# A change to a kernel

A Trainium2 kernel in Tile for eight cores. Each change is traced through the code before it is run; then its result is given, and at the end why.

## The inputs

From the reference program:

~~~python
kernel_name = 'mk_macaron_d1_jaxref_r8_1f7e15'
_drawn_inputs = setup_float32
def setup_float32(seed: int=0):
    np.random.seed(seed)
    _w = jnp.asarray
    def _L0_attn_setup():
        import jax, jax.numpy as jnp
        import numpy as np
        from math import log2, floor
        HEADS = 16
        DIM_HEAD = 64
        SCALE = DIM_HEAD ** (-0.5)
        def _get_slopes(heads):
            def pow2_slopes(n):
                start = 2 ** (-2 ** (-(log2(n) - 3)))
                return [start * start ** i for i in range(n)]
            if log2(heads).is_integer():
                return pow2_slopes(heads)
            c = 2 ** floor(log2(heads))
            return pow2_slopes(c) + pow2_slopes(2 * c)[0::2][:heads - c]
        key = jax.random.key(0)
        k1, k2, k3 = jax.random.split(key, 3)
        b, n, dim = (2, 256, 128)
        inner = HEADS * DIM_HEAD
        x = jax.random.normal(k1, (b, n, dim), dtype=jnp.float32)
        w_qkv = jax.random.normal(k2, (dim, 3 * inner), dtype=jnp.float32) * dim ** (-0.5)
        w_out = jax.random.normal(k3, (inner, dim), dtype=jnp.float32) * inner ** (-0.5)
        b_out = jnp.zeros((dim,), dtype=jnp.float32)
        return {'x': x, 'w_qkv': w_qkv, 'w_out': w_out, 'b_out': b_out}
    _L0_attn_in = _L0_attn_setup()
    def _L0_ffn_setup():
        import jax, jax.numpy as jnp
        import numpy as np
        import math
        BETA = 0.9
        THRESHOLD = 1.0
        NUM_STEPS = 5
        ALPHA = 2.0
        @jax.custom_vjp
        def spike_fn(u):
            return (u > 0).astype(u.dtype)
        def _spike_fwd(u):
            return (spike_fn(u), u)
        def _spike_bwd(u, g):
            s = jnp.pi / 2.0 * ALPHA * u
            return (g * (ALPHA / 2.0) / (1.0 + s * s),)
        spike_fn.defvjp(_spike_fwd, _spike_bwd)
        key = jax.random.key(0)
        k1, k2, k3 = jax.random.split(key, 3)
        n_embd = 128
        x = jax.random.normal(k1, (4, 256, n_embd), dtype=jnp.float32)
        W_fc = jax.random.normal(k2, (4 * n_embd, n_embd), dtype=jnp.float32) / math.sqrt(n_embd)
        W_proj = jax.random.normal(k3, (n_embd, 4 * n_embd), dtype=jnp.float32) / math.sqrt(4 * n_embd)
        return {'x': x, 'W_fc': W_fc, 'W_proj': W_proj}
    _L0_ffn_in = _L0_ffn_setup()
    _d = {'L0_attn_x': _L0_attn_in['x'], 'L0_attn_w_qkv': _L0_attn_in['w_qkv'], 'L0_attn_w_out': _L0_attn_in['w_out'], 'L0_attn_b_out': _L0_attn_in['b_out'], 'L0_ffn_W_fc': _L0_ffn_in['W_fc'], 'L0_ffn_W_proj': _L0_ffn_in['W_proj']}
    _x0 = _d['L0_attn_x']
    _d['L0_attn_x'] = jax.random.normal(jax.random.fold_in(jax.random.key(0), 1), (16, 512, 128), dtype=_x0.dtype)
    del _x0
    return _d
def setup_float32(seed=0):
    import zlib
    import numpy as np
    out = dict(_drawn_inputs(seed))
    spreads = {'L0_attn_b_out': (0.0, 0.1)}
    factors = {}
    for name, (base, spread) in spreads.items():
        noise = np.random.default_rng([zlib.crc32(name.encode()), seed]).standard_normal(out[name].shape)
        drawn = base * np.exp(spread * noise) if base else spread * noise
        out[name] = jnp.asarray(drawn.astype(out[name].dtype))
    for name, factor in factors.items():
        out[name] = (out[name] * factor).astype(out[name].dtype)
    return out
def setup_inputs():
    return {k: jnp.asarray(v).astype(jnp.bfloat16) for k, v in setup_float32(0).items()}
~~~

## The kernel

This version passes the check below.

~~~python
import math
import numpy as np
import ml_dtypes
import concourse.bass as bass
import concourse.tile as tile
from concourse import mybir
BF = mybir.dt.bfloat16
F32 = mybir.dt.float32
OP = mybir.AluOpType
ACTF = mybir.ActivationFunctionType
NCORES = 8
H = 16
DH = 64
D = 128
NTOK = 512
EPS = 1e-5
VW = 66
HV = 4
def input_shard_spec():
    return {"L0_attn_x": (("core_a", "core_b", "hbm"), None, None)}
def _slopes():
    start = 2.0 ** (-(2.0 ** -(math.log2(H) - 3)))
    return [start * start**i for i in range(H)]
def _spikes(y):
    mem, cnt, reset = 0.0, 0, 0.0
    for _ in range(5):
        reset = 1.0 if mem > 1.0 else 0.0
        mem = 0.9 * mem + y - reset
        cnt += 1 if mem > 1.0 else 0
    return cnt
def _lif_thresholds():
    ts = []
    for k in range(1, 6):
        lo, hi = 0.0, 3.0
        for _ in range(80):
            mid = 0.5 * (lo + hi)
            if _spikes(mid) >= k:
                hi = mid
            else:
                lo = mid
        ts.append(hi)
    return ts
def _alibi_weights():
    sl = np.array(_slopes())
    w = np.zeros((128, 4, H))
    jl = np.arange(128)[:, None]
    for jb in range(4):
        w[:, jb, :HV] = np.exp(sl[None, :HV] * (jl - 127) + 40.0)
        w[:, jb, HV:] = np.exp(sl[None, HV:] * (jb * 128 + jl - 511) + 40.0)
    return w
def kernel(tc, ins, outs):
    nc = tc.nc
    x, wqkv, wout = ins["L0_attn_x"], ins["L0_attn_w_qkv"], ins["L0_attn_w_out"]
    bout, wfc, wproj = ins["L0_attn_b_out"], ins["L0_ffn_W_fc"], ins["L0_ffn_W_proj"]
    out = outs[0]
    thr = _lif_thresholds()
    sl = _slopes()
    aw = _alibi_weights()
    ident_d = nc.inline_tensor(np.eye(128).astype(ml_dtypes.bfloat16), name="ident_c")
    aw_d = nc.inline_tensor(aw.reshape(128, 64).astype(np.float32), name="alibi_c")
    dec = np.zeros((128, 3, HV, VW))
    for d in range(3):
        for h in range(HV):
            dec[:, d, h, :] = np.exp(-128.0 * (d + 1) * sl[h])
    dec_d = nc.inline_tensor(dec.reshape(128, -1).astype(ml_dtypes.bfloat16), name="decay_c")
    with (
        tc.sbuf_pool(name="const", bufs=1) as cp,
        tc.sbuf_pool(name="big", bufs=1) as bp,
        tc.sbuf_pool(name="work", bufs=2) as wp,
        tc.sbuf_pool(name="pp", bufs=3) as ppool,
        tc.psum_pool(name="ps_s", bufs=2) as ps_s,
        tc.psum_pool(name="ps_o", bufs=2) as ps_o,
        tc.psum_pool(name="ps_m", bufs=2) as ps_m,
    ):
        xs = bp.tile([128, 2, 4, D], BF, name="xs")
        for b in range(2):
            nc.sync.dma_start(out=xs[:, b], in_=x[b].rearrange("(k p) d -> p k d", p=128))
        ident = cp.tile([128, 128], BF, name="ident")
        nc.scalar.dma_start(out=ident[:], in_=ident_d[:, :])
        wfc_s = cp.tile([128, 4, D], BF, name="wfc_s")
        nc.scalar.dma_start(out=wfc_s[:], in_=wfc.rearrange("(k p) d -> p k d", p=128))
        wpj_s = cp.tile([128, 512], BF, name="wpj_s")
        nc.scalar.dma_start(out=wpj_s[:], in_=wproj[:, :])
        wqkv_s = cp.tile([128, 3072], BF, name="wqkv_s")
        for i in range(3):
            nc.sync.dma_start(out=wqkv_s[:, i * 1024:(i + 1) * 1024], in_=wqkv[:, i * 1024:(i + 1) * 1024])
        alibi = cp.tile([128, 4, H], F32, name="alibi")
        nc.scalar.dma_start(out=alibi[:].rearrange("p a b -> p (a b)"), in_=aw_d[:, :])
        decay = cp.tile([128, 3, HV, VW], BF, name="decay")
        nc.scalar.dma_start(out=decay[:].rearrange("p a b c -> p (a b c)"), in_=dec_d[:, :])
        wout_s = cp.tile([128, 8, D], BF, name="wout_s")
        nc.sync.dma_start(out=wout_s[:], in_=wout.rearrange("(k p) d -> p k d", p=128))
        bias = cp.tile([128, D], BF, name="bias")
        nc.scalar.dma_start(out=bias[:], in_=bout[:].unsqueeze(0).broadcast_to([128, D]))
        mhalf = cp.tile([128, 2], F32, name="mhalf")
        nc.gpsimd.memset(mhalf[:], -0.5)
        wfcT = cp.tile([128, 4, 128], BF, name="wfcT")
        wpjT = cp.tile([128, 4, 128], BF, name="wpjT")
        for src, dst in ((wfc_s, wfcT), (wpj_s, wpjT)):
            pt = ps_m.tile([128, 4, 128], BF, name="mm")
            for k in range(4):
                sv = src[:, k] if src is wfc_s else src[:, k * 128:(k + 1) * 128]
                nc.tensor.transpose(pt[:, k], sv, ident[:])
            nc.vector.tensor_copy(out=dst[:], in_=pt[:])
        QT = [bp.tile([128, 8, NTOK], BF, name=f"QT{b}") for b in range(2)]
        KT = [bp.tile([128, 8, NTOK], BF, name=f"KT{b}") for b in range(2)]
        VA = [bp.tile([128, 4, H, VW], BF, name=f"VA{b}") for b in range(2)]
        VX = [[bp.tile([128, 3 - jb, HV, VW], BF, name=f"VX{b}_{jb}") for jb in range(3)] for b in range(2)]
        for b in range(2):
            nc.gpsimd.tensor_copy(out=VA[b][:, :, :, 64:65], in_=alibi[:].unsqueeze(3))
            nc.gpsimd.memset(VA[b][:, :, :, 65:66], 1.0)
        x1 = [bp.tile([128, 2, D], F32, name=f"x1_{u}") for u in range(4)]
        x2 = [bp.tile([128, 2, D], F32, name=f"x2_{u}") for u in range(4)]
        mine = bp.tile([128, 2, 4, D], BF, name="mine")
        every = bp.tile([128, 8, 2 * 4 * D], BF, name="every")
        def ln_T(u, src, tag):
            st = wp.tile([128, 2, 6], F32, name="st")
            mv = wp.tile([128, 2, 2], F32, name="mv")
            rs = wp.tile([128, 2], F32, name="rs")
            ve = wp.tile([128, 2], F32, name="ve")
            xn = wp.tile([128, 2, D], BF, name="xn")
            for k in range(2):
                nc.vector.bn_stats(out=st[:, k], in_=src[:, k])
                nc.vector.bn_aggr(out=mv[:, k], in_=st[:, k])
            nc.vector.tensor_scalar(out=ve[:], in0=mv[:, :, 1], scalar1=EPS, scalar2=None, op0=OP.add)
            nc.gpsimd.tensor_tensor(out=rs[:], in0=ve[:], in1=mhalf[:], op=OP.pow)
            for k in range(2):
                nc.vector.tensor_scalar(out=xn[:, k], in0=src[:, k], scalar1=mv[:, k, 0:1], scalar2=rs[:, k:k + 1],
                                        op0=OP.subtract, op1=OP.mult)
            pt = ps_m.tile([128, 2, 128], BF, name="mm")
            for k in range(2):
                nc.tensor.transpose(pt[:, k], xn[:, k], ident[:])
            xT = wp.tile([128, 256], BF, name="xT")
            nc.vector.tensor_copy(out=xT[:], in_=pt[:].rearrange("p a b -> p (a b)"))
            return xT
        def ffn(xT, resid, dst):
            hT = wp.tile([128, 4, 256], BF, name="hT")
            for g in range(2):
                hp = ps_m.tile([128, 2, 256], F32, name="mm")
                for k in range(2):
                    nc.tensor.matmul(hp[:, k], wfcT[:, 2 * g + k], xT[:], start=True, stop=True)
                hr = wp.tile([128, 2, 256], F32, name="hr")
                nc.scalar.activation(out=hr[:], in_=hp[:], func=ACTF.Relu)
                nc.vector.tensor_tensor(out=hT[:, 2 * g:2 * g + 2], in0=hr[:], in1=hp[:], op=OP.mult)
            yp = ps_m.tile([128, 2, D], F32, name="mm")
            for k in range(2):
                for f in range(4):
                    nc.tensor.matmul(yp[:, k], hT[:, f, k * 128:(k + 1) * 128], wpjT[:, f], start=f == 0, stop=f == 3)
            acc = wp.tile([128, 2, D], BF, name="acc")
            nc.vector.tensor_scalar(out=acc[:], in0=yp[:], scalar1=thr[0], scalar2=None, op0=OP.is_gt)
            for t in thr[1:]:
                nc.vector.scalar_tensor_tensor(out=acc[:], in0=yp[:], scalar=t, in1=acc[:], op0=OP.is_gt, op1=OP.add)
            nc.vector.scalar_tensor_tensor(out=dst, in0=acc[:], scalar=0.1, in1=resid, op0=OP.mult, op1=OP.add)
        def stage_a(u):
            b, half = u // 2, u % 2
            t0 = half * 256
            xu = xs[:, b, 2 * half:2 * half + 2]
            ffn(ln_T(u, xu, "a"), xu, x1[u][:])
            xT = ln_T(u, x1[u][:], "b")
            for g in range(4):
                for w0, dst in ((0, QT[b]), (1024, KT[b])):
                    pq = ps_m.tile([128, 2, 256], F32, name="mm")
                    for k in range(2):
                        p = 2 * g + k
                        nc.tensor.matmul(pq[:, k], wqkv_s[:, w0 + p * 128:w0 + (p + 1) * 128], xT[:], start=True, stop=True)
                    if w0 == 0:
                        nc.scalar.copy(out=dst[:, 2 * g:2 * g + 2, t0:t0 + 256], in_=pq[:])
                    else:
                        nc.vector.tensor_copy(out=dst[:, 2 * g:2 * g + 2, t0:t0 + 256], in_=pq[:])
            for k in range(2):
                jb = 2 * half + k
                for g in range(2):
                    pv = ps_m.tile([128, 8, DH], F32, name="mm")
                    nc.tensor.matmul(pv[:].rearrange("p a b -> p (a b)"), xT[:, k * 128:(k + 1) * 128],
                                     wqkv_s[:, 2048 + g * 512:2048 + (g + 1) * 512], start=True, stop=True)
                    nc.vector.tensor_tensor(out=VA[b][:, jb, 8 * g:8 * g + 8, 0:64], in0=pv[:],
                                            in1=alibi[:, jb, 8 * g:8 * g + 8].unsqueeze(2).broadcast_to([128, 8, DH]), op=OP.mult)
                for d in range(3 - jb):
                    nc.vector.tensor_tensor(out=VX[b][jb][:, d], in0=VA[b][:, jb, 0:HV, :], in1=decay[:, d], op=OP.mult)
        O = [bp.tile([128, 2, H, DH], BF, name=f"O{u}") for u in range(4)]
        def s_pair(u, p):
            b, half = u // 2, u % 2
            if half == 0:
                groups = [[(0, 0, 0, 256), (1, 256, 128, 256)]]
            else:
                groups = [[(3, 0, 384, 512), (0, 128, 256, 512)], [(2, 0, 256, 512), (1, 256, 256, 512)]]
            res = []
            for gi, grp in enumerate(groups):
                n = sum(i1 - i0 for _, _, i0, i1 in grp)
                sp = ps_s.tile([128, 2, 512], F32, name="S")
                for jb, c, i0, i1 in grp:
                    for e in range(2):
                        nc.tensor.matmul(sp[:, e, c:c + i1 - i0], KT[b][64 * e:64 * e + 64, p, jb * 128:(jb + 1) * 128],
                                         QT[b][64 * e:64 * e + 64, p, i0:i1], start=True, stop=True)
                pt = ppool.tile([128, 2, 512], BF, name=f"P{gi}")
                nc.scalar.activation(out=pt[:, :, 0:n], in_=sp[:, :, 0:n], func=ACTF.Exp, scale=DH ** -0.5)
                diags = [0, 256] if half == 0 else [0]
                for c in diags:
                    nc.gpsimd.affine_select(out=pt[:, :, c:c + 128], in_=pt[:, :, c:c + 128], pattern=[[0, 2], [1, 128]],
                                            compare_op=OP.is_ge, fill=0.0, base=0, channel_multiplier=-1)
                res.append(pt)
            return res
        def pcol(half, jb, ib):
            if half == 0:
                return (0, {(0, 0): 0, (0, 1): 128, (1, 1): 256}[(jb, ib)])
            return {(3, 3): (0, 0), (0, 2): (0, 128), (0, 3): (0, 256), (2, 2): (1, 0), (2, 3): (1, 128),
                    (1, 2): (1, 256), (1, 3): (1, 384)}[(jb, ib)]
        def av_pair(u, p, pts):
            b, half = u // 2, u % 2
            op = ps_o.tile([128, 2, 2, VW], F32, name="Op")
            for k in range(2):
                ib = 2 * half + k
                for e in range(2):
                    h = 2 * p + e
                    for jb in range(ib + 1):
                        gi, c = pcol(half, jb, ib)
                        d = ib - jb
                        rhs = VA[b][:, jb, h] if (h >= HV or d == 0) else VX[b][jb][:, d - 1, h]
                        nc.tensor.matmul(op[:, k, e], pts[gi][:, e, c:c + 128], rhs, start=jb == 0, stop=jb == ib)
            rc = wp.tile([128, 2, 2, 2], F32, name="rc")
            nc.vector.reciprocal(out=rc[:], in_=op[:, :, :, 64:66])
            nc.vector.tensor_tensor(out=O[u][:, :, 2 * p:2 * p + 2], in0=op[:, :, :, 0:64],
                                    in1=rc[:, :, :, 0:1].broadcast_to([128, 2, 2, DH]), op=OP.mult)
        def stage_b(u):
            prev = None
            for p in range(8):
                cur = s_pair(u, p)
                if prev is not None:
                    av_pair(u, p - 1, prev)
                prev = cur
            av_pair(u, 7, prev)
        def stage_c(u):
            b, half = u // 2, u % 2
            OT = wp.tile([128, 8, 256], BF, name="OT")
            for g in range(2):
                pt = ps_m.tile([128, 4, 2, 128], BF, name="mm")
                for q in range(4):
                    for k in range(2):
                        p = 4 * g + q
                        nc.tensor.transpose(pt[:, q, k], O[u][:, k, 2 * p:2 * p + 2].rearrange("p a b -> p (a b)"), ident[:])
                nc.vector.tensor_copy(out=OT[:, 4 * g:4 * g + 4], in_=pt[:].rearrange("p a b c -> p a (b c)"))
            xb = wp.tile([128, 2, D], F32, name="xb")
            nc.gpsimd.tensor_tensor(out=xb[:], in0=x1[u][:], in1=bias[:].unsqueeze(1).broadcast_to([128, 2, D]), op=OP.add)
            zp = ps_m.tile([128, 2, D], F32, name="mm")
            for k in range(2):
                for p in range(8):
                    nc.tensor.matmul(zp[:, k], OT[:, p, k * 128:(k + 1) * 128], wout_s[:, p], start=p == 0, stop=p == 7)
            nc.vector.tensor_tensor(out=x2[u][:], in0=zp[:], in1=xb[:], op=OP.add)
            ffn(ln_T(u, x2[u][:], "c"), x2[u][:], mine[:, b, 2 * half:2 * half + 2])
        stage_a(0)
        stage_a(1)
        stage_b(0)
        stage_a(2)
        stage_b(1)
        stage_c(0)
        stage_a(3)
        stage_b(2)
        stage_c(1)
        stage_b(3)
        stage_c(2)
        stage_c(3)
        from concourse.kernels.custom_comms.mesh import tile_mesh_allgather_device
        tile_mesh_allgather_device(tc, every[:], mine[:].rearrange("p a b c -> p (a b c)"), "R p f -> S p R f",
                                   replica_groups=[list(range(8))])
        for r in range(8):
            eng = nc.sync if r % 2 == 0 else nc.scalar
            eng.dma_start(out=out[2 * r:2 * r + 2].rearrange("b (k p) d -> p b k d", p=128),
                          in_=every[:, r].rearrange("p (b k d) -> p b k d", b=2, k=4))
~~~

## The check

Each version is built for the chip and then run in the instruction-level simulator with its race detector on. The run must end, and the outputs must be finite and agree with the reference within bounds. A version can fail by a data race, a semaphore race, a deadlock, NaN or inf, wrong values, a read of memory that it has not written, or a refusal by the build. The simulator fills memory that was never written with NaN and refuses most reads of bytes that still belong to an earlier tile. Tile gives a tile its slot at its first write; tiles of one tag take their slots in the order in which the code first writes them, while other ready work may be reordered; a deadlock over slots is found when the kernel is built.

## Change 1, to the kernel above

~~~diff
--- before.py
+++ after.py
@@ -63,57 +63,66 @@
         for h in range(HV):
             dec[:, d, h, :] = np.exp(-128.0 * (d + 1) * sl[h])
     dec_d = nc.inline_tensor(dec.reshape(128, -1).astype(ml_dtypes.bfloat16), name="decay_c")
+    pid_groups = [list(range(NCORES))]
+    units = [(0, 0), (0, 1), (1, 1), (1, 0)]
     with (
         tc.sbuf_pool(name="const", bufs=1) as cp,
         tc.sbuf_pool(name="big", bufs=1) as bp,
-        tc.sbuf_pool(name="work", bufs=2) as wp,
-        tc.sbuf_pool(name="pp", bufs=3) as ppool,
+        tc.sbuf_pool(name="work", bufs=4) as wp,
+        tc.sbuf_pool(name="pp", bufs=4) as ppool,
         tc.psum_pool(name="ps_s", bufs=2) as ps_s,
         tc.psum_pool(name="ps_o", bufs=2) as ps_o,
         tc.psum_pool(name="ps_m", bufs=2) as ps_m,
     ):
-        xs = bp.tile([128, 2, 4, D], BF, name="xs")
+        xs = bp.tile([128, 2, 2, 2, D], BF, name="xs")
+        ident = cp.tile([128, 128], BF, name="ident")
+        wfc_s = cp.tile([128, 4, D], BF, name="wfc_s")
+        wpj_s = cp.tile([128, 512], BF, name="wpj_s")
+        wqkv_s = cp.tile([128, 3072], BF, name="wqkv_s")
+        alibi = cp.tile([128, 4, H], F32, name="alibi")
+        decay = cp.tile([128, 3, HV, VW], BF, name="decay")
+        wout_s = cp.tile([128, 8, D], BF, name="wout_s")
+        bias = cp.tile([128, D], BF, name="bias")
+        bias10 = cp.tile([128, D], F32, name="bias10")
+        mhalf = cp.tile([128, 2], F32, name="mhalf")
         for b in range(2):
-            nc.sync.dma_start(out=xs[:, b], in_=x[b].rearrange("(k p) d -> p k d", p=128))
-        ident = cp.tile([128, 128], BF, name="ident")
+            nc.sync.dma_start(out=xs[:, b], in_=x[b].rearrange("(h p k) d -> p h k d", p=128, k=2))
+        nc.scalar.dma_start(out=wfc_s[:], in_=wfc.rearrange("(k p) d -> p k d", p=128))
         nc.scalar.dma_start(out=ident[:], in_=ident_d[:, :])
-        wfc_s = cp.tile([128, 4, D], BF, name="wfc_s")
-        nc.scalar.dma_start(out=wfc_s[:], in_=wfc.rearrange("(k p) d -> p k d", p=128))
-        wpj_s = cp.tile([128, 512], BF, name="wpj_s")
         nc.scalar.dma_start(out=wpj_s[:], in_=wproj[:, :])
-        wqkv_s = cp.tile([128, 3072], BF, name="wqkv_s")
         for i in range(3):
             nc.sync.dma_start(out=wqkv_s[:, i * 1024:(i + 1) * 1024], in_=wqkv[:, i * 1024:(i + 1) * 1024])
-        alibi = cp.tile([128, 4, H], F32, name="alibi")
-        nc.scalar.dma_start(out=alibi[:].rearrange("p a b -> p (a b)"), in_=aw_d[:, :])
-        decay = cp.tile([128, 3, HV, VW], BF, name="decay")
-        nc.scalar.dma_start(out=decay[:].rearrange("p a b c -> p (a b c)"), in_=dec_d[:, :])
-        wout_s = cp.tile([128, 8, D], BF, name="wout_s")
+        nc.sync.dma_start(out=alibi[:].rearrange("p a b -> p (a b)"), in_=aw_d[:, :])
+        nc.sync.dma_start(out=decay[:].rearrange("p a b c -> p (a b c)"), in_=dec_d[:, :])
         nc.sync.dma_start(out=wout_s[:], in_=wout.rearrange("(k p) d -> p k d", p=128))
-        bias = cp.tile([128, D], BF, name="bias")
-        nc.scalar.dma_start(out=bias[:], in_=bout[:].unsqueeze(0).broadcast_to([128, D]))
-        mhalf = cp.tile([128, 2], F32, name="mhalf")
+        nc.sync.dma_start(out=bias[:], in_=bout[:].unsqueeze(0).broadcast_to([128, D]))
         nc.gpsimd.memset(mhalf[:], -0.5)
+        rot = {"n": 0, "pools": [ps_m, ps_s, ps_m, ps_o, ps_m, ps_s, ps_m, ps_o]}
+        tags = {id(ps_m): "mm", id(ps_s): "S", id(ps_o): "Op"}
+        def mm_tile(shape, dt):
+            pool = rot["pools"][rot["n"] % len(rot["pools"])]
+            rot["n"] += 1
+            return pool.tile(shape, dt, name=tags[id(pool)])
         wfcT = cp.tile([128, 4, 128], BF, name="wfcT")
         wpjT = cp.tile([128, 4, 128], BF, name="wpjT")
-        for src, dst in ((wfc_s, wfcT), (wpj_s, wpjT)):
-            pt = ps_m.tile([128, 4, 128], BF, name="mm")
+        def prep_w(src, dst):
+            pt = mm_tile([128, 4, 128], BF)
             for k in range(4):
                 sv = src[:, k] if src is wfc_s else src[:, k * 128:(k + 1) * 128]
                 nc.tensor.transpose(pt[:, k], sv, ident[:])
-            nc.vector.tensor_copy(out=dst[:], in_=pt[:])
+            nc.scalar.copy(out=dst[:], in_=pt[:])
         QT = [bp.tile([128, 8, NTOK], BF, name=f"QT{b}") for b in range(2)]
         KT = [bp.tile([128, 8, NTOK], BF, name=f"KT{b}") for b in range(2)]
         VA = [bp.tile([128, 4, H, VW], BF, name=f"VA{b}") for b in range(2)]
         VX = [[bp.tile([128, 3 - jb, HV, VW], BF, name=f"VX{b}_{jb}") for jb in range(3)] for b in range(2)]
-        for b in range(2):
-            nc.gpsimd.tensor_copy(out=VA[b][:, :, :, 64:65], in_=alibi[:].unsqueeze(3))
-            nc.gpsimd.memset(VA[b][:, :, :, 65:66], 1.0)
-        x1 = [bp.tile([128, 2, D], F32, name=f"x1_{u}") for u in range(4)]
-        x2 = [bp.tile([128, 2, D], F32, name=f"x2_{u}") for u in range(4)]
-        mine = bp.tile([128, 2, 4, D], BF, name="mine")
-        every = bp.tile([128, 8, 2 * 4 * D], BF, name="every")
-        def ln_T(u, src, tag):
+        x0 = {u: bp.tile([128, 2, D], F32, name=f"x0_{u[0]}{u[1]}") for u in units}
+        x1 = {u: bp.tile([128, 2, D], F32, name=f"x1_{u[0]}{u[1]}") for u in units}
+        x1b = {u: bp.tile([128, 2, D], F32, name=f"x1b_{u[0]}{u[1]}") for u in units}
+        x2 = {u: bp.tile([128, 2, D], F32, name=f"x2_{u[0]}{u[1]}") for u in units}
+        mine = {u: bp.tile([128, 2, D], BF, name=f"mine{u[0]}{u[1]}") for u in units}
+        every = {u: bp.tile([128, 8, 2 * D], BF, name=f"every{u[0]}{u[1]}") for u in units}
+        O = {u: bp.tile([128, 2, H, DH], BF, name=f"O{u[0]}{u[1]}") for u in units}
+        def ln_T(src, eps, eng, natural):
             st = wp.tile([128, 2, 6], F32, name="st")
             mv = wp.tile([128, 2, 2], F32, name="mv")
             rs = wp.tile([128, 2], F32, name="rs")
@@ -121,65 +130,75 @@
             xn = wp.tile([128, 2, D], BF, name="xn")
             for k in range(2):
                 nc.vector.bn_stats(out=st[:, k], in_=src[:, k])
+            for k in range(2):
                 nc.vector.bn_aggr(out=mv[:, k], in_=st[:, k])
-            nc.vector.tensor_scalar(out=ve[:], in0=mv[:, :, 1], scalar1=EPS, scalar2=None, op0=OP.add)
+            nc.vector.tensor_scalar(out=ve[:], in0=mv[:, :, 1], scalar1=eps, scalar2=None, op0=OP.add)
             nc.gpsimd.tensor_tensor(out=rs[:], in0=ve[:], in1=mhalf[:], op=OP.pow)
-            for k in range(2):
-                nc.vector.tensor_scalar(out=xn[:, k], in0=src[:, k], scalar1=mv[:, k, 0:1], scalar2=rs[:, k:k + 1],
-                                        op0=OP.subtract, op1=OP.mult)
-            pt = ps_m.tile([128, 2, 128], BF, name="mm")
+            yield
+            for k in range(2):
+                eng.tensor_scalar(out=xn[:, k], in0=src[:, k], scalar1=mv[:, k, 0:1], scalar2=rs[:, k:k + 1],
+                                  op0=OP.subtract, op1=OP.mult)
+            pt = mm_tile([128, 2, 128], BF)
             for k in range(2):
                 nc.tensor.transpose(pt[:, k], xn[:, k], ident[:])
             xT = wp.tile([128, 256], BF, name="xT")
-            nc.vector.tensor_copy(out=xT[:], in_=pt[:].rearrange("p a b -> p (a b)"))
+            if natural:
+                nc.vector.tensor_copy(out=xT[:].rearrange("d (p k) -> d k p", k=2), in_=pt[:])
+            else:
+                nc.vector.tensor_copy(out=xT[:], in_=pt[:].rearrange("p a b -> p (a b)"))
+            yield
             return xT
         def ffn(xT, resid, dst):
             hT = wp.tile([128, 4, 256], BF, name="hT")
             for g in range(2):
-                hp = ps_m.tile([128, 2, 256], F32, name="mm")
+                hp = mm_tile([128, 2, 256], F32)
                 for k in range(2):
                     nc.tensor.matmul(hp[:, k], wfcT[:, 2 * g + k], xT[:], start=True, stop=True)
-                hr = wp.tile([128, 2, 256], F32, name="hr")
+                hr = wp.tile([128, 2, 256], BF, name="hr")
                 nc.scalar.activation(out=hr[:], in_=hp[:], func=ACTF.Relu)
-                nc.vector.tensor_tensor(out=hT[:, 2 * g:2 * g + 2], in0=hr[:], in1=hp[:], op=OP.mult)
-            yp = ps_m.tile([128, 2, D], F32, name="mm")
+                nc.vector.tensor_tensor(out=hT[:, 2 * g:2 * g + 2], in0=hr[:], in1=hr[:], op=OP.mult)
+                yield
+            yp = mm_tile([128, 2, D], F32)
             for k in range(2):
                 for f in range(4):
                     nc.tensor.matmul(yp[:, k], hT[:, f, k * 128:(k + 1) * 128], wpjT[:, f], start=f == 0, stop=f == 3)
-            acc = wp.tile([128, 2, D], BF, name="acc")
-            nc.vector.tensor_scalar(out=acc[:], in0=yp[:], scalar1=thr[0], scalar2=None, op0=OP.is_gt)
-            for t in thr[1:]:
-                nc.vector.scalar_tensor_tensor(out=acc[:], in0=yp[:], scalar=t, in1=acc[:], op0=OP.is_gt, op1=OP.add)
-            nc.vector.scalar_tensor_tensor(out=dst, in0=acc[:], scalar=0.1, in1=resid, op0=OP.mult, op1=OP.add)
-        def stage_a(u):
-            b, half = u // 2, u % 2
+            for i, t in enumerate(thr):
+                nc.vector.scalar_tensor_tensor(out=dst, in0=yp[:], scalar=t, in1=resid if i == 0 else dst,
+                                               op0=OP.is_gt, op1=OP.add)
+            yield
+        def stage_a(u, eng):
+            b, half = u
             t0 = half * 256
-            xu = xs[:, b, 2 * half:2 * half + 2]
-            ffn(ln_T(u, xu, "a"), xu, x1[u][:])
-            xT = ln_T(u, x1[u][:], "b")
-            for g in range(4):
-                for w0, dst in ((0, QT[b]), (1024, KT[b])):
-                    pq = ps_m.tile([128, 2, 256], F32, name="mm")
-                    for k in range(2):
-                        p = 2 * g + k
-                        nc.tensor.matmul(pq[:, k], wqkv_s[:, w0 + p * 128:w0 + (p + 1) * 128], xT[:], start=True, stop=True)
-                    if w0 == 0:
-                        nc.scalar.copy(out=dst[:, 2 * g:2 * g + 2, t0:t0 + 256], in_=pq[:])
-                    else:
-                        nc.vector.tensor_copy(out=dst[:, 2 * g:2 * g + 2, t0:t0 + 256], in_=pq[:])
-            for k in range(2):
+            xu = xs[:, b, half]
+            nc.gpsimd.tensor_scalar(out=x0[u][:], in0=xu, scalar1=10.0, scalar2=None, op0=OP.mult)
+            xT = yield from ln_T(xu, EPS, eng, False)
+            yield from ffn(xT, x0[u][:], x1[u][:])
+            xT = yield from ln_T(x1[u][:], 100.0 * EPS, eng, True)
+            nc.gpsimd.tensor_tensor(out=x1b[u][:], in0=x1[u][:], in1=bias10[:].unsqueeze(1).broadcast_to([128, 2, D]), op=OP.add)
+            def vpart(k):
                 jb = 2 * half + k
                 for g in range(2):
-                    pv = ps_m.tile([128, 8, DH], F32, name="mm")
+                    pv = mm_tile([128, 8, DH], F32)
                     nc.tensor.matmul(pv[:].rearrange("p a b -> p (a b)"), xT[:, k * 128:(k + 1) * 128],
                                      wqkv_s[:, 2048 + g * 512:2048 + (g + 1) * 512], start=True, stop=True)
                     nc.vector.tensor_tensor(out=VA[b][:, jb, 8 * g:8 * g + 8, 0:64], in0=pv[:],
                                             in1=alibi[:, jb, 8 * g:8 * g + 8].unsqueeze(2).broadcast_to([128, 8, DH]), op=OP.mult)
-                for d in range(3 - jb):
-                    nc.vector.tensor_tensor(out=VX[b][jb][:, d], in0=VA[b][:, jb, 0:HV, :], in1=decay[:, d], op=OP.mult)
-        O = [bp.tile([128, 2, H, DH], BF, name=f"O{u}") for u in range(4)]
+                    if g == 0:
+                        for d in range(3 - jb):
+                            nc.gpsimd.tensor_tensor(out=VX[b][jb][:, d], in0=VA[b][:, jb, 0:HV, :], in1=decay[:, d], op=OP.mult)
+            for g in range(4):
+                for w0, dst in ((0, QT[b]), (1024, KT[b])):
+                    pq = mm_tile([128, 2, 256], F32)
+                    for k in range(2):
+                        p = 2 * g + k
+                        nc.tensor.matmul(pq[:, k], wqkv_s[:, w0 + p * 128:w0 + (p + 1) * 128], xT[:], start=True, stop=True)
+                    nc.any.tensor_copy(out=dst[:, 2 * g:2 * g + 2, t0:t0 + 256], in_=pq[:])
+                yield
+                if g < 2:
+                    vpart(g)
+                    yield
         def s_pair(u, p):
-            b, half = u // 2, u % 2
+            b, half = u
             if half == 0:
                 groups = [[(0, 0, 0, 256), (1, 256, 128, 256)]]
             else:
@@ -206,7 +225,7 @@
             return {(3, 3): (0, 0), (0, 2): (0, 128), (0, 3): (0, 256), (2, 2): (1, 0), (2, 3): (1, 128),
                     (1, 2): (1, 256), (1, 3): (1, 384)}[(jb, ib)]
         def av_pair(u, p, pts):
-            b, half = u // 2, u % 2
+            b, half = u
             op = ps_o.tile([128, 2, 2, VW], F32, name="Op")
             for k in range(2):
                 ib = 2 * half + k
@@ -221,48 +240,78 @@
             nc.vector.reciprocal(out=rc[:], in_=op[:, :, :, 64:66])
             nc.vector.tensor_tensor(out=O[u][:, :, 2 * p:2 * p + 2], in0=op[:, :, :, 0:64],
                                     in1=rc[:, :, :, 0:1].broadcast_to([128, 2, 2, DH]), op=OP.mult)
-        def stage_b(u):
+        def stage_c(u, eng):
+            OT = wp.tile([128, 8, 256], BF, name="OT")
+            zp = None
+            for g in range(2):
+                pt = mm_tile([128, 4, 2, 128], BF)
+                for q in range(4):
+                    for k in range(2):
+                        p = 4 * g + q
+                        nc.tensor.transpose(pt[:, q, k], O[u][:, k, 2 * p:2 * p + 2].rearrange("p a b -> p (a b)"), ident[:])
+                nc.any.tensor_copy(out=OT[:, 4 * g:4 * g + 4], in_=pt[:].rearrange("p a b c -> p a (b c)"))
+                yield
+            zp = mm_tile([128, 2, D], F32)
+            for k in range(2):
+                for p in range(8):
+                    nc.tensor.matmul(zp[:, k], OT[:, p].rearrange("c (t k) -> c k t", k=2)[:, k], wout_s[:, p],
+                                     start=p == 0, stop=p == 7)
+            nc.vector.scalar_tensor_tensor(out=x2[u][:], in0=zp[:], scalar=10.0, in1=x1b[u][:], op0=OP.mult, op1=OP.add)
+            yield
+            xT = yield from ln_T(x2[u][:], 100.0 * EPS, eng, False)
+            acc = wp.tile([128, 2, D], F32, name="acc")
+            yield from ffn(xT, x2[u][:], acc[:])
+            nc.scalar.mul(out=mine[u][:], in_=acc[:], mul=0.1)
+            b, half = u
+            with tc.collective(replica_groups=pid_groups, shared_outs=[every[u][:]], sems=1) as cc:
+                (recv,) = cc.sems
+                cc.remote_dma_broadcast_einops(every[u][:], mine[u][:].rearrange("p k d -> p (k d)"), remote_sem=recv,
+                                               repeat="R p f -> S p R f")
+                cc.wait_inc(recv, 16, acquire=[every[u][:]])
+            for g in range(2):
+                nc.sync.dma_start(
+                    out=out.rearrange("(r b) (h p k) d -> b h p r (k d)", b=2, h=2, k=2)[b, half][:, 4 * g:4 * g + 4],
+                    in_=every[u][:, 4 * g:4 * g + 4])
+            yield
+        def drain(gen):
+            for _ in gen:
+                pass
+        def chain(*gens):
+            for g in gens:
+                yield from g
+        def step(gen, n):
+            for _ in range(n):
+                next(gen, None)
+        def stage_b(u, filler, per):
             prev = None
             for p in range(8):
                 cur = s_pair(u, p)
+                step(filler, per)
                 if prev is not None:
                     av_pair(u, p - 1, prev)
                 prev = cur
             av_pair(u, 7, prev)
-        def stage_c(u):
-            b, half = u // 2, u % 2
-            OT = wp.tile([128, 8, 256], BF, name="OT")
-            for g in range(2):
-                pt = ps_m.tile([128, 4, 2, 128], BF, name="mm")
-                for q in range(4):
-                    for k in range(2):
-                        p = 4 * g + q
-                        nc.tensor.transpose(pt[:, q, k], O[u][:, k, 2 * p:2 * p + 2].rearrange("p a b -> p (a b)"), ident[:])
-                nc.vector.tensor_copy(out=OT[:, 4 * g:4 * g + 4], in_=pt[:].rearrange("p a b c -> p a (b c)"))
-            xb = wp.tile([128, 2, D], F32, name="xb")
-            nc.gpsimd.tensor_tensor(out=xb[:], in0=x1[u][:], in1=bias[:].unsqueeze(1).broadcast_to([128, 2, D]), op=OP.add)
-            zp = ps_m.tile([128, 2, D], F32, name="mm")
-            for k in range(2):
-                for p in range(8):
-                    nc.tensor.matmul(zp[:, k], OT[:, p, k * 128:(k + 1) * 128], wout_s[:, p], start=p == 0, stop=p == 7)
-            nc.vector.tensor_tensor(out=x2[u][:], in0=zp[:], in1=xb[:], op=OP.add)
-            ffn(ln_T(u, x2[u][:], "c"), x2[u][:], mine[:, b, 2 * half:2 * half + 2])
-        stage_a(0)
-        stage_a(1)
-        stage_b(0)
-        stage_a(2)
-        stage_b(1)
-        stage_c(0)
-        stage_a(3)
-        stage_b(2)
-        stage_c(1)
-        stage_b(3)
-        stage_c(2)
-        stage_c(3)
-        from concourse.kernels.custom_comms.mesh import tile_mesh_allgather_device
-        tile_mesh_allgather_device(tc, every[:], mine[:].rearrange("p a b c -> p (a b c)"), "R p f -> S p R f",
-                                   replica_groups=[list(range(8))])
-        for r in range(8):
-            eng = nc.sync if r % 2 == 0 else nc.scalar
-            eng.dma_start(out=out[2 * r:2 * r + 2].rearrange("b (k p) d -> p b k d", p=128),
-                          in_=every[:, r].rearrange("p (b k d) -> p b k d", b=2, k=4))
+        prep_w(wfc_s, wfcT)
+        prep_w(wpj_s, wpjT)
+        nc.gpsimd.tensor_scalar(out=bias10[:], in0=bias[:], scalar1=10.0, scalar2=None, op0=OP.mult)
+        for b in range(2):
+            nc.gpsimd.tensor_copy(out=VA[b][:, :, :, 64:65], in_=alibi[:].unsqueeze(3))
+            nc.gpsimd.memset(VA[b][:, :, :, 65:66], 1.0)
+        a0, a1 = stage_a(units[0], nc.vector), stage_a(units[1], nc.vector)
+        done = object()
+        while next(a0, done) is not done:
+            next(a1, None)
+        rot["pools"] = [ps_m]
+        stage_b(units[0], a1, 2)
+        drain(a1)
+        f = chain(stage_a((1, 0), nc.gpsimd), stage_a((1, 1), nc.gpsimd))
+        stage_b(units[1], f, 4)
+        drain(f)
+        f = chain(stage_c(units[0], nc.vector), stage_c(units[1], nc.vector))
+        stage_b(units[2], f, 3)
+        drain(f)
+        f = stage_c(units[2], nc.vector)
+        stage_b(units[3], f, 1)
+        drain(f)
+        rot["pools"] = [ps_m, ps_s, ps_m, ps_o]
+        drain(stage_c(units[3], nc.vector))
~~~

### Trace

1. The diff, hunk by hunk.
 - `units`, `pid_groups` are new; `wp` goes 2 to 4 bufs, `pp` 3 to 4.
 - `xs` becomes [128,2,2,2,D], loaded as "(h p k) d -> p h k d"; `bias10` is new; small loads change queue.
 - `mm_tile` rotates over tags mm, S, Op.
 - Per-unit `x0`, `x1`, `x1b`, `x2`, `mine`, `every`, `O`.
 - `ln_T`, `ffn`, `stage_a`, `stage_c` become generators; residuals carry a factor of 10; `hr` is bf16.
 - `VX` moves to GpSimd.
 - `tile_mesh_allgather_device` is replaced by four `tc.collective` blocks with one semaphore each, and two stores per unit.
 - The driver interleaves generators with `stage_b`.

2. Token layout. Token = 256h + 2p + k. Does the causal attention still see tokens in order? First `ln_T` (natural False) gives column k*128+p, and `ffn` slices `k*128:(k+1)*128`, so row p of `yp[:, k]` matches `x0[u][p, k]`. The second `ln_T` writes `xT[:].rearrange("d (p k) -> d k p", k=2)`: PSUM [k=1, p=3] goes to column 7, which is token 7. Q, K and V are therefore in natural order, and `t0 = half*256` and `jb = 2*half+k` hold. Shapes on both sides are [128,2,128].

3. Return from natural order. `OT` column is (k block, token), thus 0..255 natural. `"c (t k) -> c k t"[:, k]` picks columns 2t+k: for k=1, t=0 column 1, t=127 column 255. The product row t, k matches `x1b[u][t, k]`. The third `ln_T` is non-natural and consistent with `ffn`. The store uses "(h p k)" again with (k d) of 256 contiguous elements; both sides are [128,4,256].

4. Scaling. x0 = 10x; x1 = 10x + count = 10(x + 0.1 count). LN of ten times the value needs 100 EPS, as written. x2 = 10z + x1 + 10 bias. The last `ffn` adds the count and `mul=0.1` ends it. The loop for i=0 reads `resid`, later trips read `dst`; five thresholds are summed in fp32. The algebra is exact.

5. Precision of `hr`. relu rounds to bf16, then the square rounds again: up to about 2^-8 relative from the first rounding. Some spike counts near a threshold may flip, 0.1 each. The earlier code already rounded h² to bf16; the extra error is of the same order. The check's bounds are not printed, so a small risk remains.

6. First writes before reads. `bias10`, both VA columns 64 and 65, and `wfcT`/`wpjT` are traced before `a0` first advances, because a generator body runs only at `next`. VX reads `VA[b][:, jb, 0:HV, :]` inside g == 0; that trip wrote heads 0..7, which contain 0..3. All 66 columns exist. `xs[:, b, half]` is covered by its b DMA.

7. Does attention start before its keys exist? `while next(a0, done) is not done` exhausts `a0`; `stage_b((0,0))` uses only blocks 0 and 1, which `a0` wrote. `drain(a1)` precedes `stage_b((0,1))`. Both b=1 stages are drained before `stage_b((1,1))`, which comes before (1,0). Stage c of units 0 and 1 runs beside units[2]; their `O` is complete. Stage c of units[2] follows its own `stage_b`. All reads are traced after the writes.

8. PSUM banks. S: [128,2,512] fp32 is 2 banks × 2 slots = 4. Op: 1 × 2 = 2. mm: 2. The sum is 8 of 8. Tiles lent from Op are at most 2048 B: [2,256] fp32, [8,64] fp32, and bf16 [4,2,128], so the Op slot stays one bank. Lent S tiles fit in its two banks. A matmul output such as `pq[:, k]` is 1 KiB within one bank.

9. Accumulation. `zp[:, 0]` runs its eight matmuls before `zp[:, 1]` starts; a start clears bits, not data, over the bank, and group 0 is complete by then. The Trainium skill's PSUM page states that rule. `yp` and `op` likewise run one group at a time. The tile `sp[:, e]` puts the two 64-row tiles in separate banks.

10. Slot deadlock. Is any PSUM tile held across a `yield`? `pt` is copied before it; `hp` is read by the Relu alone; `yp` is read by the five DVE ops, then yield; `pq` and `pv` are consumed at once. So none is open while the other generator claims a slot. SBUF: `xT` from `ln_T` lives across yields; with two interleaved units at most two live xT, with 4 slots. `hT`, `mv`, `rs` are the same. P0: `prev` and `cur` are 2 of 4. No cycle forms.

11. SBUF space. const ≈ 15.2 KB; big ≈ 109.2 KB (QT/KT 32.8, VA 16.9, VX 6.3, four x sets 16.4, every 16.4, O 16.4, mine 2, xs 2); work ≈ 9.3 KB × 4 = 37.3; pp 2 × 2048 × 4 = 16.4. About 178 KB, against roughly 208 KiB usable. It fits with wide room.

12. Operand legality. GpSimd ops (`x0`, `x1b`, VX, xn in the second pair, `bias10`) touch SBUF only. The GpSimd page warns that consecutive Pool instructions do not order different cores; these operands stay in the same partitions, and Tile places the waits. `nc.any.tensor_copy` from PSUM is not routed to GpSimd. DVE `scalar_tensor_tensor` has one PSUM input, `yp` or `zp`. Step-2 bf16 as the stationary operand is a free-dimension step. The bf16 PSUM write is by transposes of even, unit-step runs.

13. Collective. Each of four blocks names its own `every[u]`, written once, so no later round overwrites data still being stored. `cc.wait_inc(recv, 16, acquire=[every[u][:]])` must count all eight senders. The library lines that fix a sender's share per destination are not printed; 16 completions over 8 destinations gives 2 each, and 8 senders × 2 = 16 is consistent. Could a fast peer's increments for the next unit satisfy this wait? That depends on how `sems=1` is allotted and on the ready signals, also not printed; a relative increment within a context suggests per-block handling. The einops string is the one the replaced call used, so `every[u][:, r]` holds rank r, and out rows 2r+b match the sharding.

14. Collective inside a filler. The `with` block opens and closes between two yields, so no attention instruction is traced inside it. All cores run the same unit order, so rounds match. The stores read `every[u]` after the acquire. No crossbar transpose is in flight in this kernel, so that hang has no partner.

15. Weighing. Layout, scaling, readiness, banks, slots and space all close on printed lines. The riskiest new access is the read of `every[u]` after remote writes, closed by `cc.wait_inc(recv, 16, acquire=[every[u][:]])` as far as the printed lines reach. Remaining doubt is that count, a possible semaphore race, and the bf16 `hr`. The forecast is a pass.

Verdict before the run: it passes the check (chance of passing: 80 in 100).

### Result

The version passed the check.

## Why change 1 passed

A near version read memory that it had not written, or went out of bounds:

~~~text
concourse.bass_interp.WorkerFailure: Worker process crashed during simulation: 1 (exit code 1), 2 (exit code 1), 3 (exit code 1), 4 (exit code 1), 5 (exit code 1), 6 (exit code 1), 7 (exit code 1), 8 (exit code 1)
Worker 1 raised RuntimeError: Attempt to read data for sbuf tensor VA0_145 (id: 23) accessed memory that's partially uninitialized
(The other workers' errors are in this exception's `raised`, and on stderr.)
~~~

From that version to this one:

~~~diff
--- before.py
+++ after.py
@@ -295,11 +295,11 @@
         prep_w(wpj_s, wpjT)
         nc.gpsimd.tensor_scalar(out=bias10[:], in0=bias[:], scalar1=10.0, scalar2=None, op0=OP.mult)
+        for b in range(2):
+            nc.gpsimd.tensor_copy(out=VA[b][:, :, :, 64:65], in_=alibi[:].unsqueeze(3))
+            nc.gpsimd.memset(VA[b][:, :, :, 65:66], 1.0)
         a0, a1 = stage_a(units[0], nc.vector), stage_a(units[1], nc.vector)
         done = object()
         while next(a0, done) is not done:
             next(a1, None)
-        for b in range(2):
-            nc.gpsimd.tensor_copy(out=VA[b][:, :, :, 64:65], in_=alibi[:].unsqueeze(3))
-            nc.gpsimd.memset(VA[b][:, :, :, 65:66], 1.0)
         rot["pools"] = [ps_m]
         stage_b(units[0], a1, 2)
~~~

The place most easily broken is the set-up of columns 64 and 65 of `VA`. Inside `vpart(k)`, with `g == 0`, the VX multiply reads `in0=VA[b][:, jb, 0:HV, :]`, all 66 columns, while the matching `tensor_tensor` writes only `0:64`. The other two come from `nc.gpsimd.tensor_copy(out=VA[b][:, :, :, 64:65], ...)` and the memset of `65:66`. Tile derives dependencies from the order in which instructions are traced, so both must be traced before `next(a0, done)` first reaches `vpart`. Here the loop over `b` stands before `a0` and `a1` are advanced, and generator bodies run only at `next`.

In the near version the same two lines follow the `while` loop. `a0` is then exhausted first, and its VX multiplies read columns 64 and 65 of `VA[0]` with no earlier write to wait for. The message names exactly `VA0_145`, "partially uninitialized": 64 of 66 columns written. The rule is the message's; the order is the code's.

The collectives hold too: each of the four blocks has its own `every[u]`, a push adds 2 from each of 8 senders, so 16 is the full count, and the stores wait for it through `acquire=[every[u][:]]`.

The trace in hindsight. Step 6 decided it: it named the VA columns 64 and 65 as traced before `a0` first advances and noted that VX reads all 66 columns. Step 4's "The algebra is exact" holds for the factor of 10. Recounts: banks 4 + 2 + 2 = 8; senders 8 × 2 = 16. Step 1's "small loads change queue" is loose: `alibi`, `decay` and `bias` moved to sync, while `ident`, `wfc_s` and `wpj_s` stayed on scalar. Step 13 rested on left-out library lines and guessed the share of 2; that share is a settled fact. Step 5's doubt over bf16 `hr` is settled for these inputs by the pass. Step 14's remark on a transpose hang is about the chip, not run.

To carry over. When stage bodies become generators and set-up writes move, find the first `next` that reaches a full-width read and check that each column of the tile, helper columns included, has a writer traced before it.
